# A change to a kernel

A Trainium2 kernel in raw Bass. Each change is traced through the code before it is run; then its result is given, and at the end why.

## The inputs

From the reference program:

~~~python
kernel_name = 'mk_seq_preln_d4_jaxref_r8_4e0b3b'
~~~

The reference program's inputs, by name, type and shape:

~~~text
L0_attn_x: float32 [16, 512, 128]
L0_attn_qkv_w: float32 [128, 384]
L0_attn_qkv_b: float32 [384]
L0_attn_out_w: float32 [128, 128]
L0_attn_out_b: float32 [128]
L0_attn_norm1_w: float32 [128]
L0_attn_norm2_w: float32 [128]
L0_attn_mlp_w1: float32 [128, 512]
L0_attn_mlp_b1: float32 [512]
L0_attn_mlp_w2: float32 [512, 128]
L0_attn_mlp_b2: float32 [128]
L0_ffn_W_r: float32 [128, 128]
L0_ffn_W_k: float32 [128, 128]
L0_ffn_W_v: float32 [128, 128]
L0_ffn_mu_r: float32 [128]
L0_ffn_mu_k: float32 [128]
L1_attn_Wq: float32 [128, 16, 64]
L1_attn_Wkv_down: float32 [128, 32]
L1_attn_Wk_up: float32 [32, 16, 64]
L1_attn_Wv_up: float32 [32, 16, 64]
L1_attn_Wout: float32 [16, 64, 128]
L1_ffn_router_w0: float32 [128, 32]
L1_ffn_wg0: float32 [32, 128, 64]
L1_ffn_wu0: float32 [32, 128, 64]
L1_ffn_wd0: float32 [32, 64, 128]
L1_ffn_router_w1: float32 [128, 32]
L1_ffn_wg1: float32 [32, 128, 64]
L1_ffn_wu1: float32 [32, 128, 64]
L1_ffn_wd1: float32 [32, 64, 128]
L2_attn_Wq: float32 [128, 128]
L2_attn_bq: float32 [128]
L2_attn_Wk: float32 [128, 128]
L2_attn_bk: float32 [128]
L2_attn_Wv: float32 [128, 128]
L2_attn_bv: float32 [128]
L2_attn_Wo: float32 [128, 128]
L2_attn_bo: float32 [128]
L2_ffn_router_w: float32 [8, 128]
L2_ffn_expert_weights: float32 [8, 128, 128]
L3_attn_norm_w: float32 [128]
L3_attn_in_proj_w: float32 [772, 128]
L3_attn_conv_w: float32 [512, 4]
L3_attn_conv_b: float32 [512]
L3_attn_dt_bias: float32 [4]
L3_attn_A_log: float32 [4]
L3_attn_D_param: float32 [4]
L3_attn_gate_w: float32 [256]
L3_attn_out_proj_w: float32 [128, 256]
L3_ffn_gamma1: float32 [128]
L3_ffn_Wq: float32 [128, 128]
L3_ffn_bq: float32 [128]
L3_ffn_Wdown: float32 [128, 64]
L3_ffn_bdown: float32 [64]
L3_ffn_Wup: float32 [64, 256]
L3_ffn_bup: float32 [256]
L3_ffn_Wo: float32 [128, 128]
L3_ffn_bo: float32 [128]
L3_ffn_gamma2: float32 [128]
L3_ffn_Wg: float32 [128, 8]
L3_ffn_bg: float32 [8]
L3_ffn_We: float32 [8, 128, 128]
~~~

## The kernel

This version passes the check below. Parts that the changes do not touch are left out, as marked.

~~~python
from contextlib import ExitStack
import numpy as np
import concourse.bass as bass
from concourse import mybir
ALU = mybir.AluOpType
ACT = mybir.ActivationFunctionType
AX = mybir.AxisListType.X
F32 = mybir.dt.float32
BF16 = mybir.dt.bfloat16
U32 = mybir.dt.uint32
SEQS, T, D = 16, 512, 128
TAPS = 4
PAD = TAPS - 1
P = 128
NT = T // P
PAIR = (0, 1)
H = 16
DH = D // H
HG = 4
LAT = 32
HD1 = 64
NE1, HID = 32, 64
NE2 = 8
DI, NH3, HP3, NS3 = 256, 4, 64, 128
NEG = -1e30
# ... lines 26 to 32 stand in the diff
        def pair_sb(name, shape, dt=F32):
            return [sb(f"{name}{q}", shape, dt) for q in PAIR]
        resident = [name for name in dram if name not in SETUP_ONLY]
        W = {name: sb("w_" + name, list(dram[name].shape), dram[name].dtype)[:] for name in resident}
# ... lines 37 to 44 left out
        B = pair_sb("b", [P, NT, D])
        HR = pair_sb("hres", [P, NT, D])
        F = pair_sb("f", [P, PAD + T])
# ... lines 48 to 54 left out
        NMAX = [sb(f"nmax{i}", [P, HG]) for i in range(4)]
        PR = [sb(f"prob{i}", [P, T]) for i in range(3)]
        PT = [sb(f"probt{i}", [P, NT, P]) for i in range(3)]
        def cut(q, at, *shape):
            n = int(np.prod(shape))
            assert at + n <= 7168
            v = arena[q][:, at:at + n]
            names = " ".join("abc"[:len(shape)])
            kw = {k: s for k, s in zip("abc", shape)}
            return v.rearrange(f"p ({names}) -> p {names}", **kw) if len(shape) > 1 else v
        bank = [ctx.enter_context(nc.psum_tensor(f"bank{i}", [P, 512], F32)) for i in range(8)]
        def pb(q, b):
            return bank[4 * q + b][:]
        def pb3(q, b, n=4):
            return bank[4 * q + b][:].rearrange("p (t d) -> p t d", t=n)
        at = 0
# ... lines 71 to 82 left out
        with nc.Block() as block:
            @block.sync
            def _(sp):
                for name, ap in dram.items():
                    sp.dma_start(W[name], ap).then_inc(setup["weights_loaded"], 16)
                sp.wait_ge(setup["weights_loaded"], 16 * len(dram))
# ... lines 89 to 95 left out
            def _(pe):
                pe.wait_ge(setup["weights_loaded"], 16 * len(dram))
                for h in range(H):
                    o, c = HD1 * (h % 2), h // 2
                    last = pe.matmul(bank[h % 2][:, (h // 2) * LAT:(h // 2 + 1) * LAT], W["l1_wq_t"][o:o + HD1, c],
                                     W["l1_wk_t"][o:o + HD1, c], start=True, stop=True)
                for h in range(H):
                    o, c, g, j = HD1 * (h % 2), h // 2, h // HG, h % HG
                    last = pe.matmul(bank[2 + h % 2][LAT * g:LAT * (g + 1), j * P:(j + 1) * P],
                                     W["l1_wv_t"][o:o + HD1, c], W["l1_wout"][o:o + HD1, c],
                                     start=True, stop=True)
                last.then_inc(setup["absorbed"], 1)
            @block.vector
            def _(dve):
# ... lines 110 to 113 left out
                for j in range(HG):
                    dve.tensor_copy(absorbed_o[:, j], bank[2 + j % 2][:, j * P:(j + 1) * P])
                dve.tensor_scalar(one_minus_mu[:], W["l0f_mu"], -1.0, 1.0, ALU.mult, ALU.add)
                dve.tensor_tensor(taps_in[:], W["l3_cw"], W["l3_win"][:, DI:DI + 4 * P].unsqueeze(1).broadcast_to(
                    [P, TAPS, 4 * P]), ALU.mult)
                dve.wait_ge(setup["exp_a"], 1)
                dve.tensor_scalar(neg_a[:], neg_a[:], -1.0, None, ALU.mult)
            @block.scalar
# ... lines 122 to 127 stand in the diff
                 for q in PAIR]
        l0_tmp = [cut(q, 6768, 2, H * (DH + 1)) for q in PAIR]
        l0_rec = PR[2][:]
        l0_y = [[B[q][:].rearrange("p t d -> p (t d)"), PR[q][:], cut(q, 1024, T), cut(q, 3712, T)] for q in PAIR]
        VAT = [VA[q][:, 0:NT * H * (DH + 1)].rearrange("p (t h c) -> p t h c", t=NT, h=H) for q in PAIR]
        l0_gelu = [cut(q, 0, 4, T) for q in PAIR]
# ... lines 134 to 142 stand in the diff
        at_y = [[t[q][:].rearrange("p t d -> p (t d)") for t in (A, B, HR)] + [cut(q, 6656, T)] for q in PAIR]
        mo_lg = [cut(q, 0, 8, NE1) for q in PAIR]
# ... lines 145 to 152 left out
        mo_ct = [cut(q, 1632, 512) for q in PAIR]
# ... lines 154 to 157 left out
        mo_fb = [cut(q, 2656, 2, T) for q in PAIR]
# ... lines 159 to 174 left out
        sg = Signals()
# ... lines 176 to 179 left out
        with nc.Fori(0, SEQS // 2) as pair:
            for first, last in PARTS:
                sg = Signals()
                with nc.Block(no_gpsimd_drain=True) as block:
                    @block.sync
                    def _(sp):
# ... lines 186 to 191 stand in the diff
                            sp.dma_start(dst, X[q][:]).then_inc(sg["x_stored"], 16)
                        if last == LAYERS:
                            sp.wait_ge(sg["x_stored"], 32)
                    @block.gpsimd
                    def _(pool):
                        n = 0
                        for layer in range(first, last):
                            for kind in norms_of_layer[layer]:
                                for q in PAIR:
# ... lines 201 to 207 left out
                                    pool.wait_ge(sg["var_eps"], n + 1)
                                    pool.tensor_tensor(RS[q][:], VE[q][:], minus_half[:],
# ... lines 210 to 224 stand in the diff
                        norm = [0]
                        counts = {}
                        def done(ins):
                            chain[0] += 1
                            ins.then_inc(sg["dve_order"], 1)
                            dve.wait_ge(sg["dve_order"], chain[0])
                        def rstd():
                            norm[0] += 1
                            dve.wait_ge(sg["rstd_ready"], norm[0])
# ... lines 234 to 257 left out
                        def attention(tag):
                            for n, unit, block, ended in STEPS:
# ... lines 260 to 268 left out
                                if block is not None and not on_act(block[0]):
# ... lines 270 to 273 left out
                                    dve.tensor_copy(PT[b % 3][:].rearrange("p t d -> p (t d)"),
                                                    bank[3 + b % 2][:]).then_inc(sg[tag + "_probt_dve"], 1)
                                if block is not None and block[1:] == (0, 0):
                                    c = block[0] // len(BLOCKS)
                                    dve.wait_ge(sg[tag + "_exp"], len(UNITS) * (c + 1))
# ... lines 279 to 287 left out
                        def l0_attention():
# ... lines 289 to 296 left out
                            for q in PAIR:
                                dve.memset(l0_st[q][:, :, :, H * (DH + 1):], 0.0)
                                for half in range(2):
                                    dve.wait_ge(sg["l0_kv_mm"], 2 * q + half + 1)
                                    kv = pb3(q, 2 + half, 2)
                                    bias = W["l0_bkv"].unsqueeze(1)
                                    dve.tensor_tensor(B[q][:, 2 * half:2 * half + 2], kv[:, :, 0:D],
                                                      bias[:, :, 0:D].broadcast_to([P, 2, D]), ALU.add)
                                    for u in range(2):
                                        i = dve.tensor_tensor(VAT[q][:, 2 * half + u, :, 0:DH],
                                                              kv[:, u, D:2 * D].rearrange("p (h c) -> p h c", h=H),
                                                              W["l0_bkv"][:, D:2 * D].rearrange("p (h c) -> p h c", h=H),
                                                              ALU.add)
                                    done(i)
                                for t in range(NT):
                                    for s in range(2):
                                        i = dve.tensor_scalar(l0_kcs[q][:, t, s], B[q][:, t], 0.0,
# ... lines 314 to 320 stand in the diff
                                    dve.wait_ge(sg["l0_state_mm"], (NT - 1) * q + c + 1)
                                    s_ps = pb(q, c)[:, 0:2 * H * (DH + 1)].rearrange("p (s c) -> p s c", s=2)
                                    bd = W["l0_diag"].unsqueeze(1).broadcast_to([P, 2, H * (DH + 1)])
                                    st = l0_st[q][:, :, :, 0:H * (DH + 1)]
# ... lines 325 to 330 left out
                            def divide(c):
                                q, j = divmod(c, HG)
                                dve.wait_ge(sg["l0_norm_mm"], c + 1)
                                dve.tensor_scalar(l0_rec, bank[7][:], 1e-6, None, ALU.add).then_inc(sg["l0_norm"], 1)
# ... lines 335 to 362 left out
                        def l0_channel_mix():
# ... lines 364 to 367 left out
                            for q in PAIR:
                                dve.wait_ge(sg["c_f"], q + 1)
                                for s in range(2):
                                    done(dve.tensor_scalar(l0_qcs[q][:, s], F[q][:, PAD - 1:PAD - 1 + T], one_minus_mu[:, s:s + 1], None,
                                                           ALU.mult))
                                    dve.scalar_tensor_tensor(l0_qcs[q][:, s], F[q][:, PAD:], W["l0f_mu"][:, s:s + 1],
                                                             l0_qcs[q][:, s], ALU.mult, ALU.add).then_inc(sg["c_x"], 1)
# ... lines 375 to 425 left out
                        def thirds(c, c3, ready):
                            done(dve.tensor_copy(c3[:, :, 0], c))
                            done(dve.tensor_tensor(c, c, c3[:, :, 0], ALU.subtract))
                            done(dve.tensor_copy(c3[:, :, 1], c))
                            done(dve.tensor_tensor(c, c, c3[:, :, 1], ALU.subtract))
                            dve.tensor_copy(c3[:, :, 2], c).then_inc(sg[ready], 1)
                        def l1_moe():
# ... lines 433 to 444 left out
                            for q in PAIR:
                                for n in range(NE1):
# ... lines 447 to 453 left out
                                    dve.tensor_tensor(mo_h[k % 3], mo_h[k % 3], bank[4 + k % 2][:],
                                                      ALU.mult).then_inc(sg["m_h"], 1)
                            for q in PAIR:
                                dve.wait_ge(sg["m_back_mm"], q + 1)
                                done(dve.tensor_tensor(X[q][:], X[q][:], pb3(q, 0), ALU.add))
                        def l2_attention():
                            for q in PAIR:
                                layernorm_stats(q)
# ... lines 462 to 472 stand in the diff
                                    [P, NT, D]), ALU.add).then_inc(sg["l2_v"], 1)
                            attention("l2")
                            for q in PAIR:
                                done(dve.tensor_tensor(X[q][:], X[q][:],
# ... lines 477 to 490 stand in the diff
                            for q in PAIR:
                                layernorm_apply(q, "n_a")
                            for q in PAIR:
                                lg = mo_lg[q][:, 0:NT, 0:NE2]
                                dve.wait_ge(sg["n_logits_mm"], q + 1)
                                done(dve.tensor_copy(lg, pb(q, 1)[:, 0:NT * NE2].rearrange("p (t e) -> p t e", t=NT)))
                                idx, w = top2(q, lg, NE2, NT, True)
# ... lines 498 to 508 left out
                                done(dve.tensor_tensor(X[q][:], X[q][:], t3.unsqueeze(2).broadcast_to([P, NT, D]),
                                                       ALU.add))
                                c = mo_c[q][:, 0:NT, 0:NE2]
# ... lines 512 to 521 stand in the diff
                                layernorm_stats(q)
                            for q in PAIR:
                                layernorm_apply(q, None)
                                rms_stats(q, A[q][:], B[q][:])
                            for q in PAIR:
                                rms_apply(q, A[q], B[q], "l3_b")
# ... lines 528 to 607 left out
                        def l3_ffn():
# ... lines 609 to 657 left out
                            for q in PAIR:
# ... lines 659 to 661 left out
                                done(dve.tensor_tensor(lg, pb(q, 1)[:, 0:NT * NE2].rearrange("p (t e) -> p t e", t=NT),
                                                       W["l3f_bg"].unsqueeze(1).broadcast_to([P, NT, NE2]), ALU.add))
                                done(dve.tensor_reduce(red, lg, AX, ALU.max))
                                dve.tensor_tensor(lg, lg, red.unsqueeze(2).broadcast_to([P, NT, NE2]),
                                                  ALU.subtract).then_inc(sg["f_gate"], 1)
                                dve.wait_ge(sg["f_gexp"], q + 1)
                                done(dve.tensor_reduce(red, lg, AX, ALU.add))
                                done(dve.reciprocal(red, red))
# ... lines 670 to 679 stand in the diff
                            layer()
                        if last == LAYERS:
                            dve.engine_nop().then_inc(sg["layers_done"], 2)
                    @block.scalar
                    def _(act):
                        top = [0]
                        def to_f(q, wait, n, ready, scale=1.0, b=0):
                            act.wait_ge(sg[wait], n)
                            act.activation(F[q][:, PAD:], pb(q, b), ACT.Copy, scale=scale).then_inc(sg[ready], 1)
                        def attention(tag):
                            for n, unit, block, ended in STEPS:
                                if unit is not None:
# ... lines 692 to 699 left out
                                    for u, g in enumerate(heads):
                                        e = act.activation(at_pr[k % len(at_pr)][:, u * w:(u + 1) * w],
                                                           bank[k % 3][:, u * w:(u + 1) * w], ACT.Exp,
                                                           bias=NMAX[k % 4][:, u:u + 1],
                                                           accum_out=at_sum[:, c % 2, HG * i + g:HG * i + g + 1])
                                    e.then_inc(sg[tag + "_exp"], 1)
                                if block is not None and on_act(block[0]):
# ... lines 707 to 710 left out
                                    act.activation(PT[b % 3][:].rearrange("p t d -> p (t d)"), bank[3 + b % 2][:],
                                                   ACT.Copy).then_inc(sg[tag + "_probt_act"], 1)
# ... lines 713 to 723 left out
                        def l0_attention():
                            for q in PAIR:
# ... lines 726 to 735 stand in the diff
                                    act.wait_ge(sg["l0_av"], NT * (c - 1))
                                    act.activation(l0_y[(c - 2) // HG][(c - 2) % HG], bank[5 + c % 2][:], ACT.Copy
                                                   ).then_inc(sg["l0_y"], 1)
                                if c < QUARTETS:
                                    q, j = divmod(c, HG)
# ... lines 741 to 747 stand in the diff
                            for q in PAIR:
                                for m in range(4):
                                    act.wait_ge(sg["l0_up_mm"], 4 * q + m + 1)
                                    act.activation(l0_gelu[q][:, m], pb(q, 2 + m % 2), ACT.Gelu_apprx_tanh,
                                                   bias=W["l0_b1"][:, m:m + 1]).then_inc(sg["l0_gelu"], 1)
                        def l0_channel_mix():
                            for q in PAIR:
                                to_f(q, "c_turn", q + 1, "c_f")
                            for q in PAIR:
                                act.wait_ge(sg["c_k_mm"], q + 1)
                                act.activation(l0_gelu[q][:, 0], pb(q, 2), ACT.Relu).then_inc(sg["c_relu"], 1)
                            for q in PAIR:
                                act.wait_ge(sg["c_r_mm"], q + 1)
                                act.activation(B[q][:], pb3(q, 3), ACT.Tanh, scale=0.5).then_inc(sg["c_tanh"], 1)
# ... lines 762 to 770 left out
                        def l1_moe():
# ... lines 772 to 775 left out
                            for q in PAIR:
                                for g in range(2):
                                    act.wait_ge(sg["m_ct_mm"], 2 * q + g + 1)
                                    act.activation(mo_ct[q].bitcast(BF16)[0:96, g * T:(g + 1) * T],
                                                   pb(q, 2 + g).bitcast(BF16)[0:96, 0:T], ACT.Copy).then_inc(sg["m_ct"], 1)
                            for q in PAIR:
                                for n in range(NE1):
# ... lines 783 to 786 left out
                                    act.activation(mo_silu[k % 3], bank[k % 2][:], ACT.Silu).then_inc(sg["m_silu"], 1)
                            for q in PAIR:
                                act.wait_ge(sg["m_down"], NE1 * (q + 1))
                                act.activation(mo_acc[q], bank[6 + q][:], ACT.Copy).then_inc(sg["m_acc"], 1)
# ... lines 791 to 794 left out
                        def small_ct(q, tag):
                            act.wait_ge(sg[tag + "_ct_mm"], q + 1)
                            act.activation(mo_ct[q].bitcast(BF16)[0:24, 0:T], pb(q, 2).bitcast(BF16)[0:24, 0:T],
                                           ACT.Copy).then_inc(sg[tag + "_ct"], 1)
# ... lines 799 to 805 left out
                        def l3_mamba():
# ... lines 807 to 811 left out
                            for q in PAIR:
                                act.wait_ge(sg["l3_expdt"], q + 1)
                                act.activation(ma_sm[q][:, 1], ma_sm[q][:, 10], ACT.Ln, bias=1.0).then_inc(sg["l3_ln"], 1)
                            for q in PAIR:
                                for c in range(4):
                                    act.wait_ge(sg["l3_xb_mm"], 4 * q + c + 1)
                                    act.activation(ma_xc[q][:, c], pb(q, c % 2), ACT.Silu,
                                                   bias=W["l3_cb"][:, c:c + 1]).then_inc(sg["l3_xc"], 1)
                            for q in PAIR:
                                for half in range(2):
                                    act.wait_ge(sg["l3_z_mm"], 2 * q + half + 1)
# ... lines 823 to 843 left out
                        def l3_ffn():
                            for q in PAIR:
                                to_f(q, "f_turn", q + 1, "f_f", W["l3f_g1"][:, 0:1])
                            for q in PAIR:
                                act.wait_ge(sg["f_down_mm"], q + 1)
                                act.activation(ht_dt[q][0:64], pb(q, 0)[0:64], ACT.Identity,
                                               bias=W["l3f_bd"][0:64, 0:1]).then_inc(sg["f_dt"], 1)
                            for q in PAIR:
                                act.wait_ge(sg["f_sc"], q + 1)
                                act.activation(ht_sc[q], ht_sc[q], ACT.Exp, scale=DH ** -0.5).then_inc(sg["f_exp"], 1)
# ... lines 854 to 867 left out
                    def _(pe):
                        def turn(q, src, wait, n, ready, b=0):
# ... lines 870 to 884 left out
                        def attention(tag, scores, values):
                            last = None
                            for n, unit, block, ended in STEPS:
                                if unit is not None:
# ... lines 889 to 898 left out
                                    pe.matmul(s[:, :, P * i:], ident_b,
                                              W["mask_b"].unsqueeze(1).broadcast_to([P, len(heads), P]), start=False,
                                              stop=True, skip_group_check=True).then_inc(sg[tag + "_scores"], 1)
                                if block is not None:
                                    b, i, m = block
                                    c = b // len(BLOCKS)
                                    pe.wait_ge(sg[tag + "_exp"], len(UNITS) * c + last_unit_of(i) + 1)
# ... lines 906 to 913 left out
                                if last is not None:
# ... lines 915 to 920 left out
                                    for g in range(HG):
                                        ins = pe.matmul(bank[5 + c % 2][32 * g:32 * (g + 1), P * i:P * (i + 1)],
                                                        values(q, m, HG * g + j), PT[b % 3][:, g],
                                                        start=(i == NT - 1 and m == 0), stop=(m == i),
                                                        skip_group_check=True)
                                    ins.then_inc(sg[tag + "_av"], 1)
                                last = block
# ... lines 928 to 938 left out
                        def l0_attention():
# ... lines 940 to 954 left out
                            for q in PAIR:
                                pe.wait_ge(sg["l0_kcs"], q + 1)
                                pe.wait_ge(sg["l0_q"], q + 1)
# ... lines 958 to 964 left out
                            pe.wait_ge(sg["l0_qcs"], 2)
                            units = NT * QUARTETS
                            for n in range(units + 3):
                                if n < units:
                                    (q, j), c = divmod(n // NT, HG), n % NT
                                    tok = slice(c * P, (c + 1) * P)
                                    if n >= 3:
                                        pe.wait_ge(sg["l0_probt"], n - 2)
# ... lines 973 to 980 stand in the diff
                                    c4, c = divmod(m, NT)
                                    q, j = divmod(c4, HG)
                                    tok = slice(c * P, (c + 1) * P)
# ... lines 984 to 986 left out
                                    out_of = [bank[5 + c4 % 2][32 * g:32 * (g + 1), tok] for g in range(HG)]
# ... lines 988 to 1004 left out
                            for q in PAIR:
                                pe.wait_ge(sg["l0_ctx"], HG * (q + 1))
                                for t in range(NT):
                                    for j in range(HG):
                                        i = pe.matmul(pb3(q, 1)[:, t], l0_y[q][j][:, t * P:(t + 1) * P],
                                                      W["l0_wo4"][:, j], start=(j == 0), stop=(j == HG - 1),
                                                      skip_group_check=True)
# ... lines 1012 to 1021 left out
                            for q in PAIR:
                                pe.wait_ge(sg["l0_gelu"], 4 * (q + 1))
                                for t in range(NT):
                                    for m in range(4):
                                        i = pe.matmul(pb3(q, 1)[:, t], l0_gelu[q][:, m, t * P:(t + 1) * P],
                                                      W["l0_w2"][:, m], start=(m == 0), stop=(m == 3),
                                                      skip_group_check=True)
# ... lines 1029 to 1046 left out
                        def l1_attention():
# ... lines 1048 to 1065 left out
                            for q in PAIR:
                                pe.wait_ge(sg["l1_y"], 2 * HG)
                                for t in range(NT):
                                    for j in range(HG):
                                        i = pe.matmul(pb3(q, 2)[:, t], at_y[q][j][:, t * P:(t + 1) * P],
                                                      absorbed_o[:, j], start=(j == 0), stop=(j == HG - 1),
                                                      skip_group_check=True)
                                i.then_inc(sg["l1_out_mm"], 1)
                        def l1_moe():
# ... lines 1075 to 1088 left out
                            for q in PAIR:
                                for n in range(NE1 + 2):
# ... lines 1091 to 1104 left out
                                    if n >= 2:
                                        k = q * NE1 + n - 2
                                        pe.wait_ge(sg["m_h"], k + 1)
                                        pe.matmul(bank[6 + q][:], W["mo_wd"][:, (n - 2) * P:(n - 1) * P], mo_h[k % 3],
                                                  start=(n == 2), stop=(n == NE1 + 1),
                                                  skip_group_check=True).then_inc(sg["m_down"], 1)
# ... lines 1111 to 1115 left out
                        def l2_attention():
                            for q in PAIR:
                                turn(q, A[q], "l2_a", q + 1, "l2_turn", b=3)
                            for q in PAIR:
                                pe.wait_ge(sg["l2_f"], q + 1)
                                for s, w in enumerate(("l2_wk", "l2_wq")):
                                    pe.matmul(pb(q, s), W[w], F[q][:, PAD:], start=True,
                                              stop=True).then_inc(sg["l2_qk_mm"], 1)
# ... lines 1124 to 1133 stand in the diff
                            for q in PAIR:
                                pe.wait_ge(sg["l2_y"], 2 * HG)
                                for t in range(NT):
                                    for j in range(HG):
                                        i = pe.matmul(pb3(q, 1)[:, t], at_y[q][j][:, t * P:(t + 1) * P],
# ... lines 1139 to 1162 stand in the diff
                            for t in range(NT):
                                i = pe.transpose(pb(q, 2).bitcast(BF16)[0:24, t * P:(t + 1) * P], c3[:, t], ident_b)
                            i.then_inc(sg[tag + "_ct_mm"], 1)
                        def l2_moe():
                            for q in PAIR:
                                turn(q, A[q], "n_a", q + 1, "n_turn")
                            for q in PAIR:
                                pe.wait_ge(sg["n_f"], q + 1)
# ... lines 1171 to 1179 stand in the diff
                            for q in PAIR:
                                pe.wait_ge(sg["l3_f"], q + 1)
# ... lines 1182 to 1214 left out
                            for t in range(NT):
                                tok = slice(t * P, (t + 1) * P)
                                for q in PAIR:
# ... lines 1218 to 1229 left out
                                    pe.matmul(pb(q, 0), ident_b, W["mask_tb"].unsqueeze(1).broadcast_to([P, NH3, P]),
                                              start=False, stop=True,
                                              skip_group_check=True).then_inc(sg["l3_decay_mm"], 1)
# ... lines 1233 to 1270 left out
                        def l3_ffn():
                            for q in PAIR:
                                turn(q, B[q], "f_b", q + 1, "f_turn")
                            for q in PAIR:
# ... lines 1275 to 1279 left out
                                for t in range(NT):
                                    o = pb3(q, 2 + t // 2, 2)[:, t % 2]
                                    pe.matmul(o, ht_dt[q][0:64, t * P:(t + 1) * P], W["l3f_wup"], start=True, stop=False,
                                              skip_group_check=True)
                                    pe.matmul(o, W["ones"][0:1, :], W["l3f_bup"], start=False, stop=True,
                                              skip_group_check=True).then_inc(sg["f_kv_mm"], 1)
# ... lines 1286 to 1290 left out
                            for q in PAIR:
                                turn(q, B[q], "f_b2", q + 1, "f_turn3")
                            for q in PAIR:
                                pe.wait_ge(sg["f_f3"], q + 1)
# ... lines 1295 to 1303 stand in the diff
                numbers = sorted(s.num for s in pool_of_signals)
                assert numbers == list(range(numbers[0], numbers[-1] + 1)), numbers
                nc.vector.sem_clear(range(numbers[0], numbers[-1] + 1))
                nc.all_engine_barrier()
UNITS = ([(3, (g,)) for g in range(HG)] + [(2, (g,)) for g in range(HG)] + [(1, (0, 1)), (1, (2, 3)), (0, (0, 1, 2, 3))])
BLOCKS = [(i, m) for i in (3, 2, 1, 0) for m in range(i + 1)]
QUARTETS = len(PAIR) * HG
# ... lines 1311 to 1318 left out
def steps():
    out, b, n, ended = [], 0, 0, None
    units, blocks = len(UNITS) * QUARTETS, len(BLOCKS) * QUARTETS
    while b < blocks or ended is not None:
        unit = (n,) + UNITS[n % len(UNITS)] if n < units else None
        i, m = BLOCKS[b % len(BLOCKS)]
        ready = b < blocks and len(UNITS) * (b // len(BLOCKS)) + last_unit_of(i) + 2 <= n
        out.append((n, unit, (b, i, m) if ready else None, ended))
        ended = b // len(BLOCKS) if ready and (i, m) == BLOCKS[-1] else None
# ... lines 1328 to 1333 stand in the diff
def tables():
    f4 = np.float32
    bf = mybir.dt.np(BF16)
    pos = np.arange(T, dtype=np.float64)
    cs = np.stack([np.cos(np.pi / 2 * pos / T), np.sin(np.pi / 2 * pos / T)])
# ... lines 1339 to 1367 left out
    sel8 = np.zeros((3, NE2, NE2, P))
# ... lines 1369 to 1372 left out
def kernel(**inputs):
# ... lines 1374 to 1426 left out
    a["l3f_bup"] = g["L3_ffn_bup"].reshape(H, 2, DH).transpose(1, 0, 2).reshape(1, 2 * D)
    a["l3f_wo"], a["l3f_bo"] = g["L3_ffn_Wo"], rows(g["L3_ffn_bo"])
    a["l3f_wg"], a["l3f_bg"] = g["L3_ffn_Wg"], rows(g["L3_ffn_bg"])
    a["l3f_we"] = g["L3_ffn_We"].transpose(1, 0, 2).reshape(D, -1)
    a = {k: np.ascontiguousarray(v) for k, v in a.items()}
    nc = bacc.Bacc("TRN2", target_bir_lowering=False, num_devices=1)
    dram = {k: nc.dram_tensor(k, v.shape, mybir.dt.from_np(v.dtype), kind="ExternalInput").ap() for k, v in a.items()}
# ... lines 1434 to 1439 stand in the diff
~~~

## The check

Each version is built for the chip and then run in the instruction-level simulator with its race detector on. The run must end, and the outputs must be finite and agree with the reference within bounds. A version can fail by a data race, a semaphore race, a deadlock, NaN or inf, wrong values, a read of memory that it has not written, or a refusal by the build. The simulator fills memory that was never written with NaN and refuses most reads of bytes that still belong to an earlier tile.

## Change 1, to the kernel above

~~~diff
--- before.py
+++ after.py
@@ -26,7 +26,7 @@
 LAYERS = 8
 PARTS = ((0, 4), (4, 8))
 L2_ATTENTION = 4
-def program(nc, dram, x_in, out):
+def program(nc, dram, x_in, out, scratch):
     with ExitStack() as ctx:
         def sb(name, shape, dt=F32):
             return ctx.enter_context(nc.sbuf_tensor(name, shape, dt))
@@ -122,6 +122,8 @@
             def _(act):
                 act.wait_ge(setup["weights_loaded"], 16 * len(dram))
                 act.activation(neg_a[:], W["l3_alog"], ACT.Exp).then_inc(setup["exp_a"], 1)
+        l0_q, l0_k = ([cut(q, T * i, T) for q in PAIR] for i in range(2))
+        l0_km = [[cut(c, 1664 + T * g, T) for g in range(HG)] for c in range(2)]
         l0_kcs = [cut(q, 3712, NT, 2, P) for q in PAIR]
         l0_qcs = [cut(q, 4736, 2, T) for q in PAIR]
         l0_st = [cut(q, 5760, (NT - 1) * 2 * (H * (DH + 1) + 24)).rearrange("p (c s d) -> p c s d", c=NT - 1, s=2)
@@ -134,9 +136,12 @@
         at_q = [cut(q, 0, HG, T) for q in PAIR]
         at_lm = [cut(q, 2048, HG, T) for q in PAIR]
         at_lv = [cut(q, 4096, NT, LAT) for q in PAIR]
-        at_q2, at_k2 = ([cut(q, T * i, T) for q in PAIR] for i in range(2))
-        at_va = [cut(q, 1024, NT, D + 24) for q in PAIR]
-        at_km = [[cut(c, 1664 + T * g, T) for g in range(HG)] for c in range(2)]
+        at_va = [cut(q, 0, NT, D + 24) for q in PAIR]
+        at_kq = [(B[q][:].rearrange("p t d -> p (t d)"), HR[q][:].rearrange("p t d -> p (t d)")) for q in PAIR]
+        at_parts = [cut(q, 608, 2 * 3 * T // 2).bitcast(BF16).rearrange("p (o r t) -> p o r t", o=2, r=3)
+                    for q in PAIR]
+        at_stack = [cut(half, 2160, 2 * HG * T // 2).bitcast(BF16).rearrange("p (o g t) -> p o g t", o=2, g=HG)
+                    for half in range(2)]
         at_pr = [PR[i][:] for i in range(3)] + [cut(q, 4736 + T * i, T) for q in PAIR for i in range(3)]
         at_sum = cut(0, 6272, 2, NT * HG)
         at_rec = cut(0, 6304, NT * HG)
@@ -186,6 +191,26 @@
                         for q in PAIR if first == 0 else ():
                             src = x_in[bass.ds(pair, 1), q].rearrange("b (t p) d -> p (b t) d", p=P)
                             sp.dma_start(X[q][:], src).then_inc(sg[f"x_loaded{q}"], 16)
+                        for q in PAIR if first <= L2_ATTENTION < last else ():
+                            for o in range(2):
+                                sp.wait_ge(sg["l2_parts"], 2 * q + o + 1)
+                                for r in range(3):
+                                    sp.dma_start(scratch[q, o, :, r], at_parts[q][:, o, r]
+                                                 ).then_inc(sg[f"l2_written{q}"], 16)
+                            sp.wait_ge(sg[f"l2_written{q}"], 6 * 16)
+                            for half in range(2):
+                                if q == 0:
+                                    sp.wait_ge(sg["l2_pads"], 4)
+                                else:
+                                    sp.wait_ge(sg["l2_scores"], len(UNITS) * 2 * (half + 1))
+                                for r in range(2):
+                                    for n, parts in enumerate(PRODUCTS):
+                                        for o in range(2):
+                                            src = scratch[q, o].rearrange("(g j) r d t -> g j r d t", j=HG)
+                                            row = 64 * r + DH * n
+                                            sp.dma_start(at_stack[half][row:row + DH, o],
+                                                         src[:, 2 * half + r, parts[o]].rearrange("g d t -> d g t")
+                                                         ).then_inc(sg[f"l2_stacked{q}{half}"], 16)
                         for q in PAIR if last == LAYERS else ():
                             dst = out[bass.ds(pair, 1), q].rearrange("b (t p) d -> p (b t) d", p=P)
                             sp.wait_ge(sg["layers_done"], q + 1)
@@ -210,15 +235,11 @@
                                                        ALU.pow).then_inc(sg["rstd_ready"], 1)
                                     n += 1
                             if layer == L2_ATTENTION:
-                                for c in range(QUARTETS):
-                                    q, j = divmod(c, HG)
-                                    pool.wait_ge(sg["l2_qk"], 2 * q + 1)
-                                    if c >= 2:
-                                        pool.wait_ge(sg["l2_scores"], len(UNITS) * (c - 1))
-                                    for g in range(HG):
-                                        h = HG * g + j
-                                        pool.tensor_scalar(at_km[c % 2][g], at_k2[q], W["of_head"][:, h:h + 1], None,
-                                                           ALU.mult).then_inc(sg["l2_km"], 1)
+                                pool.wait_ge(sg["rstd_ready"], n)
+                                for m in range(4):
+                                    row = 32 + 64 * (m % 2)
+                                    pool.memset(at_stack[m // 2][row:row + 32], 0.0).then_inc(sg["l2_pads"], 1)
+                                    pool.wait_ge(sg["l2_pads"], m + 1)
                     @block.vector
                     def _(dve):
                         chain = [0]
@@ -314,7 +335,7 @@
                                                               W["l0_cs_tok"][:, s, t:t + 1], ALU.max, ALU.mult)
                                 i.then_inc(sg["l0_kcs"], 1)
                                 dve.wait_ge(sg["l0_q"], q + 1)
-                                dve.tensor_tensor(l0_qcs[q], at_q2[q].unsqueeze(1).broadcast_to([P, 2, T]),
+                                dve.tensor_tensor(l0_qcs[q], l0_q[q].unsqueeze(1).broadcast_to([P, 2, T]),
                                                   W["l0_cs_feat"], ALU.mult).then_inc(sg["l0_qcs"], 1)
                             for q in PAIR:
                                 for c in range(NT - 1):
@@ -462,11 +483,11 @@
                             for q in PAIR:
                                 layernorm_apply(q, "l2_a")
                             for q in PAIR:
-                                for s, (dst, bias, table) in enumerate(((at_k2, "l2_bk", "l2_rope_k"),
-                                                                        (at_q2, "l2_bq", "l2_rope_q"))):
+                                for s, (bias, table) in enumerate((("l2_bk", "l2_rope_k"), ("l2_bq", "l2_rope_q"))):
                                     dve.wait_ge(sg["l2_qk_mm"], 2 * q + s + 1)
-                                    dve.scalar_tensor_tensor(dst[q], pb(q, s), W[bias], W[table],
-                                                             ALU.add, ALU.mult).then_inc(sg["l2_qk"], 1)
+                                    done(dve.scalar_tensor_tensor(at_kq[q][s], pb(q, s), W[bias], W[table],
+                                                                  ALU.add, ALU.mult))
+                                    thirds(at_kq[q][s].unsqueeze(1), at_parts[q][:, s].unsqueeze(1), "l2_parts")
                                 dve.wait_ge(sg["l2_v_mm"], q + 1)
                                 dve.memset(at_va[q][:, :, D:], 0.0)
                                 dve.tensor_tensor(at_va[q][:, :, 0:D], pb3(q, 2), W["l2_bv"].unsqueeze(1).broadcast_to(
@@ -477,14 +498,15 @@
                                                        W["l2_bo"].unsqueeze(1).broadcast_to([P, NT, D]), ALU.add))
                                 dve.wait_ge(sg["l2_out_mm"], q + 1)
                                 done(dve.tensor_tensor(X[q][:], X[q][:], pb3(q, 1), ALU.add))
-                        def dense_moe(q, tag, c):
+                        def dense_moe(tag):
                             for e in range(NE2):
-                                k = q * NE2 + e
-                                dve.wait_ge(sg[tag + "_weights"], k + 1)
-                                if e >= 2:
-                                    dve.wait_ge(sg[tag + "_up"], k - 1)
-                                dve.tensor_tensor(mo_fb[q][:, e % 2], F[q][:, PAD:], pb(q, 1 + e % 2),
-                                                  ALU.mult).then_inc(sg[tag + "_fb"], 1)
+                                for q in PAIR:
+                                    k = 2 * e + q
+                                    dve.wait_ge(sg[tag + "_weights"], k + 1)
+                                    if e >= 2:
+                                        dve.wait_ge(sg[tag + "_up"], k - 3)
+                                    dve.tensor_tensor(mo_fb[q][:, e % 2], F[q][:, PAD:], pb(q, 1 + e % 2),
+                                                      ALU.mult).then_inc(sg[tag + "_fb"], 1)
                         def l2_moe():
                             for q in PAIR:
                                 layernorm_stats(q)
@@ -512,10 +534,9 @@
                                 onehots(q, c, mo_t[q][:, 0:NT, 0:NE2], idx, w0, w1, NE2, NT)
                                 thirds(c, mo_c3[q][:, 0:NT * 12].bitcast(BF16).rearrange("p (g s e) -> p g s e", s=3, e=NE2),
                                        "n_c3")
-                            for q in PAIR:
-                                dense_moe(q, "n", None)
-                            for q in PAIR:
-                                dve.wait_ge(sg["n_up"], NE2 * (q + 1))
+                            dense_moe("n")
+                            for q in PAIR:
+                                dve.wait_ge(sg["n_up"], 2 * NE2 - 1 + q)
                                 done(dve.tensor_tensor(X[q][:], X[q][:], pb3(q, 3), ALU.add))
                         def l3_mamba():
                             for q in PAIR:
@@ -670,10 +691,9 @@
                                 done(dve.tensor_tensor(lg, lg, red.unsqueeze(2).broadcast_to([P, NT, NE2]), ALU.mult))
                                 thirds(lg, mo_c3[q][:, 0:NT * 12].bitcast(BF16).rearrange("p (g s e) -> p g s e", s=3, e=NE2),
                                        "f_c3")
-                            for q in PAIR:
-                                dense_moe(q, "f", None)
-                            for q in PAIR:
-                                dve.wait_ge(sg["f_up"], NE2 * (q + 1))
+                            dense_moe("f")
+                            for q in PAIR:
+                                dve.wait_ge(sg["f_up"], 2 * NE2 - 1 + q)
                                 done(dve.tensor_tensor(X[q][:], X[q][:], pb3(q, 3), ALU.add))
                         for layer in (l0_attention, l0_channel_mix, l1_attention, l1_moe, l2_attention, l2_moe,
                                       l3_mamba, l3_ffn)[first:last]:
@@ -726,10 +746,10 @@
                                 to_f(q, "l0_turn", q + 1, "l0_f", W["l0_n1"][:, 0:1])
                             for q in PAIR:
                                 act.wait_ge(sg["l0_k_mm"], q + 1)
-                                act.activation(at_k2[q], pb(q, 0), ACT.Relu, bias=W["l0_bk"][:, 0:1]
+                                act.activation(l0_k[q], pb(q, 0), ACT.Relu, bias=W["l0_bk"][:, 0:1]
                                                ).then_inc(sg["l0_k"], 1)
                                 act.wait_ge(sg["l0_q_mm"], q + 1)
-                                act.activation(at_q2[q], pb(q, 1), ACT.Relu, bias=W["l0_bq"][:, 0:1]
+                                act.activation(l0_q[q], pb(q, 1), ACT.Relu, bias=W["l0_bq"][:, 0:1]
                                                ).then_inc(sg["l0_q"], 1)
                             for c in range(QUARTETS + 2):
                                 if c >= 2:
@@ -741,7 +761,7 @@
                                     act.wait_ge(sg["l0_k"], q + 1)
                                     for g in range(HG):
                                         h = HG * g + j
-                                        act.activation(at_km[c % 2][g], at_k2[q], ACT.Copy,
+                                        act.activation(l0_km[c % 2][g], l0_k[q], ACT.Copy,
                                                        scale=W["of_head"][:, h:h + 1]).then_inc(sg["l0_km"], 1)
                             for q in PAIR:
                                 to_f(q, "l0_turn3", q + 1, "l0_f3", W["l0_n2"][:, 0:1])
@@ -973,8 +993,8 @@
                                     for g in range(HG):
                                         if c == 0:
                                             pe.wait_ge(sg["l0_km"], n + g + 1)
-                                        i = pe.matmul(bank[n % 3][:, g * P:(g + 1) * P], at_km[n // NT % 2][g][:, tok],
-                                                      at_q2[q][:, tok], start=True, stop=True)
+                                        i = pe.matmul(bank[n % 3][:, g * P:(g + 1) * P], l0_km[n // NT % 2][g][:, tok],
+                                                      l0_q[q][:, tok], start=True, stop=True)
                                     i.then_inc(sg["l0_scores"], 1)
                                 if 2 <= n < units + 2:
                                     m = n - 2
@@ -1124,10 +1144,11 @@
                                 tokens_by(q, 2, W["l2_wv"], D).then_inc(sg["l2_v_mm"], 1)
                             pe.wait_ge(sg["l2_v"], 2)
                             def scores(q, i, h):
-                                c, g = HG * q + h % HG, h // HG
+                                half, r, g = h % HG // 2, h % 2, h // HG
                                 if i == NT - 1:
-                                    pe.wait_ge(sg["l2_km"], HG * c + g + 1)
-                                return at_q2[q][:, P * i:P * (i + 1)], at_km[c % 2][g][:, 0:P * (i + 1)]
+                                    pe.wait_ge(sg[f"l2_stacked{q}{half}"], 16 * STACK_LOADS)
+                                stack = at_stack[half][64 * r:64 * (r + 1)]
+                                return stack[:, 1, g, P * i:P * (i + 1)], stack[:, 0, g, 0:P * (i + 1)]
                             def values(q, m, h):
                                 return at_va[q][:, m, DH * h:DH * h + 32]
                             attention("l2", scores, values)
@@ -1139,24 +1160,25 @@
                                                       W["l2_wo4"][:, j], start=(j == 0), stop=(j == HG - 1),
                                                       skip_group_check=True)
                                 i.then_inc(sg["l2_out_mm"], 1)
-                        def gated_experts(q, tag, weights):
-                            acc = pb3(q, 3)
+                        def gated_experts(tag, weights):
                             for e in range(NE2 + 1):
-                                if e < NE2:
-                                    k = q * NE2 + e
-                                    if e >= 2:
+                                for q in PAIR:
+                                    k = 2 * e + q
+                                    if e < NE2:
+                                        if e == 0:
+                                            pe.wait_ge(sg[tag + "_ct"], q + 1)
+                                        if e >= 2:
+                                            pe.wait_ge(sg[tag + "_fb"], k - 3)
+                                        pe.matmul(pb(q, 1 + e % 2), W["sel8"][:, e * P:(e + 1) * P],
+                                                  mo_ct[q].bitcast(BF16)[0:24, 0:T], start=True,
+                                                  stop=True).then_inc(sg[tag + "_weights"], 1)
+                                    if e >= 1:
                                         pe.wait_ge(sg[tag + "_fb"], k - 1)
-                                    pe.matmul(pb(q, 1 + e % 2), W["sel8"][:, e * P:(e + 1) * P],
-                                              mo_ct[q].bitcast(BF16)[0:24, 0:T], start=True,
-                                              stop=True).then_inc(sg[tag + "_weights"], 1)
-                                if e >= 1:
-                                    k = q * NE2 + e - 1
-                                    pe.wait_ge(sg[tag + "_fb"], k + 1)
-                                    for t in range(NT):
-                                        i = pe.matmul(acc[:, t], mo_fb[q][:, (e - 1) % 2, t * P:(t + 1) * P],
-                                                      weights[:, (e - 1) * P:e * P], start=(e == 1 and t == 0),
-                                                      stop=(e == NE2), skip_group_check=True)
-                                    i.then_inc(sg[tag + "_up"], 1)
+                                        for t in range(NT):
+                                            i = pe.matmul(pb3(q, 3)[:, t], mo_fb[q][:, (e - 1) % 2, t * P:(t + 1) * P],
+                                                          weights[:, (e - 1) * P:e * P], start=(e == 1 and t == 0),
+                                                          stop=(e == NE2), skip_group_check=True)
+                                        i.then_inc(sg[tag + "_up"], 1)
                         def small_turn(q, tag):
                             pe.wait_ge(sg[tag + "_c3"], q + 1)
                             c3 = mo_c3[q][:, 0:NT * 12].bitcast(BF16).rearrange("p (g e) -> p g e", e=24)
@@ -1171,9 +1193,7 @@
                                 tokens_by(q, 1, W["l2f_router"], NE2).then_inc(sg["n_logits_mm"], 1)
                             for q in PAIR:
                                 small_turn(q, "n")
-                            for q in PAIR:
-                                pe.wait_ge(sg["n_ct"], q + 1)
-                                gated_experts(q, "n", W["l2f_we"])
+                            gated_experts("n", W["l2f_we"])
                         def l3_mamba():
                             for q in PAIR:
                                 turn(q, B[q], "l3_b", q + 1, "l3_turn_b")
@@ -1295,9 +1315,7 @@
                                 tokens_by(q, 1, W["l3f_wg"], NE2).then_inc(sg["f_gate_mm"], 1)
                             for q in PAIR:
                                 small_turn(q, "f")
-                            for q in PAIR:
-                                pe.wait_ge(sg["f_ct"], q + 1)
-                                gated_experts(q, "f", W["l3f_we"])
+                            gated_experts("f", W["l3f_we"])
                         for layer in (l0_attention, l0_channel_mix, l1_attention, l1_moe, l2_attention, l2_moe,
                                       l3_mamba, l3_ffn)[first:last]:
                             layer()
@@ -1328,6 +1346,8 @@
         b, n = b + ready, n + 1
     return out
 STEPS = steps()
+PRODUCTS = ((0, 0), (1, 0), (0, 1), (1, 1), (2, 0), (0, 2))
+STACK_LOADS = 2 * len(PRODUCTS) * 2
 SETUP_ONLY = ("l3_cw", "l1_wq_t", "l1_wk_t", "l1_wv_t", "l1_wout")
 def on_act(b):
     return b % 5 == 2
@@ -1434,6 +1454,7 @@
     x = np.ascontiguousarray(g["L0_attn_x"]).reshape(SEQS // 2, 2, T, D)
     x_in = nc.dram_tensor("x_in", x.shape, F32, kind="ExternalInput").ap()
     out = nc.dram_tensor("x_out", x.shape, F32, kind="ExternalOutput").ap()
-    program(nc, dram, x_in, out)
+    scratch = nc.dram_tensor("scratch", (2, 2, H, 3, DH, T), BF16).ap()
+    program(nc, dram, x_in, out, scratch)
     a["x_in"] = x
     return run(nc, [a], core_ids=[0]).results[0]["x_out"].reshape(SEQS, T, D)
~~~

### Trace

1. Hunks in order.
   - `program` gains `scratch`.
   - `l0_q`, `l0_k`, `l0_km` are new names.
   - `at_va` moves to offset 0. `at_kq` sits over `B`/`HR`. `at_parts` is at 608 and `at_stack` at 2160.
   - SP gains the scratch writes and stack loads, with `l2_parts`, `l2_written{q}`, `l2_pads`, `l2_stacked{q}{half}`.
   - Pool drops the `at_km` products and memsets four pads.
   - The l0 code on DVE, ACT and PE takes the renamed buffers.
   - DVE l2 writes K and Q to `at_kq`, then calls `thirds` into `at_parts`.
   - `dense_moe` and `gated_experts` interleave the pair, `k = 2 * e + q`. The final waits become `2 * NE2 - 1 + q`.
   - PE `scores` reads `at_stack` with K = 64.
   - `PRODUCTS`, `STACK_LOADS` and the DRAM `scratch` are added.

2. l0 names. `l0_q` is offset 0 and `l0_k` is 512, as `at_q2`, `at_k2` were. `l0_km` is 1664 + 512g, as `at_km` was. All printed l0 uses are renamed, so the bytes are unchanged.

3. Arena layout in l2, in fp32 words:
   - `at_va` 4*152 = 608, so 0..608.
   - `at_parts` 2*3*512/2 = 1536, so 608..2144.
   - `at_stack` 2*4*512/2 = 2048, so 2160..4208.
   - `at_pr` 4736..6272, `at_sum` 6272..6304, `at_rec` 6304..6320, the fourth `at_y` 6656..7168.

   Nothing overlaps. The last value slice is 120..152, its last 24 columns being the zeroed ones.

4. Is there a leftover reader when Pool starts its memsets? `L2_ATTENTION = 4` is the first layer of part (4, 8), in its own `nc.Block`, so l1_moe's arena users belong to the earlier block. Pool also waits `rstd_ready` at n, met by its own pow instructions after DVE's `stats_ready`. No cycle arises, since DVE's statistics need nothing from the pads.

5. Pads. m = 0..3 give rows 32, 96 of half 0, then 32, 96 of half 1, each 32 partitions. SP waits `l2_pads` 4 before the q = 0 loads. The loads write rows 64r + 8n for n = 0..5, that is 48 rows of each 64. Rows 32..47 are written over after the memset, and 48..63 stay zero. The q = 1 loads leave 48..63 alone. Every byte PE reads is written, across both o, four g and 512 columns.

6. DVE production. `done(dve.scalar_tensor_tensor(at_kq[q][s], ...))` waits before `thirds`. In `thirds`, c is [P,1,512] and `c3[:, :, 0]` of [P,1,3,512] is [P,1,512]. The dependent operations are wrapped in `done`, and the last copy increments `l2_parts`. Counts are 1, 2 for q = 0 and 3, 4 for q = 1, matching `2 * q + o + 1`.

7. Can `at_y` overwrite `B` or `HR` while `at_kq` is still read? `at_y` values come from `_av` matmuls, which need scores, stack loads, scratch and `l2_parts`. The last read of `at_kq` precedes that increment. PE transposes `A`, not `B`/`HR`, so the early write does not disturb `turn`. What the norm helpers keep in `B`/`HR` is left out.

8. Scratch. Three DMAs per o give 6*16 = 96 on `l2_written{q}`, and SP waits for all 96 before any read. The Trainium skill says queue order does not order two DMAs and that the full completion count is what shows data landed. Here the full total is awaited and no partial count is used. All three r and both o are written, so no scratch byte is read unwritten. The destination `scratch[q, o, :, r]` is [16, 8, 512] and the source is [128, 512]. Element counts and order agree (128 = 16*8). Whether the builder wants equal shapes is not shown, so this stays a small open risk.

9. Stack loads. `src[:, 2 * half + r, parts[o]]` is [g, d, t], turned to [8, 4, 512], and the destination is [8, 4, 512] with partitions in dim 0. Loads per (q, half): 2*6*2 = 24. `STACK_LOADS = 2 * 6 * 2` = 24, so PE awaits 384, exactly the total.

10. Reuse for q = 1. `UNITS` has 4+4+2+1 = 11 entries. Half 0 holds j = 0, 1, so q = 0 is done with it after 22 scores, and half 1 after 44. The waits are 22 and 44. `_scores` is attached to the mask matmul, and the Trainium skill says matmuls finish in program order, so the reads of the stack are over.

11. Deadlock? PE reaches unit 44, the first of q = 1, and waits `l2_stacked10`. SP needs `l2_parts` 3, 4 (DVE issued them before attention) and 22 scores, already given. For unit 66, the wait on `l2_stacked11` needs 44 scores. Units with i < 3 follow i = 3 of the same quartet, so they are covered. SP's store waits come after these loops. The order closes.

12. Operands of `scores`. h = 4g + j gives half = j//2 and r = j%2, matching the load's 2*half + r. lhsT is Q (o = 1), [64, 128], and rhs is K (o = 0), up to [64, 512], both bf16, starting at partition 0 or 64. One unit uses a single r, so its head matmuls share the row group. The six products cover hi, mid and low down to second order, dropping only about 2^-24 terms, so precision stays near fp32.

13. Interleaved experts, PE. e = 0: weights k = 0, 1 after ct 1, 2. e = 1: weights 2, then fb >= 1 and up 0; weights 3, fb >= 2, up 1. e = 2, q = 0: k = 4, fb >= 1 frees the bank of item 0; then fb >= 3 for item 2. e = 8: fb >= 15, 16, the total. DVE at k = 4 waits up >= 1, which frees `mo_fb[0][0]` from item 0. For k = 15 it waits up 12, the count of item 11 (e = 5, q = 1). All agree.

14. Final X adds: item 14 is q = 0's last, count 15; item 15 gives 16. Matches `2 * NE2 - 1 + q`. The accumulator `pb(q, 3)` starts at e = 1, t = 0, once per bank, and nothing else opens a group there. `pb(q, 2)` is rewritten at e = 1 only after ct q + 1 was awaited. Both orders hold for tags n and f.

15. Next pair iteration: scratch is rewritten by SP a whole Fori trip later, after PE consumed all stack loads and the blocks ended. The Pool memset comes in a later block too. This is ordered.

16. Weighing: no fault was found in the printed lines. The riskiest access is the q = 1 reload of `at_stack`, closed by `sp.wait_ge(sg["l2_scores"], len(UNITS) * 2 * (half + 1))`. What remains open is builder acceptance of the unequal DMA shapes and of the added signals, whose pool size is left out. A pass is forecast.

Verdict before the run: it passes the check (chance of passing: 84 in 100).

### Result

The version passed the check.

## Why change 1 passed

A near version failed with a data race:

~~~text
RaceCondition: Serialization hazard (Pool instruction with Q7 core 2 writing SBUF partitions 32-47 then Pool instruction with Q7 core 0 writing SBUF partitions 32-47): the earlier instruction is Pool instruction #38 and engine Pool is only synchronized with Pool instructions through #37 when the current instruction issues; two Q7 cores both reading, or both writing, the same 16 SBUF partitions at the same time can corrupt data and hang the Pool engine (seen on trn2 hardware). Make the Pool engine wait for the earlier instruction's completion before it issues the current one.
Earlier instruction:
[cut]
~~~

From that version to this one:

~~~diff
--- before.py
+++ after.py
@@ -236,7 +236,9 @@
                                     n += 1
                             if layer == L2_ATTENTION:
-                                for stack in at_stack:
-                                    for row in (32, 96):
-                                        pool.memset(stack[row:row + 32], 0.0).then_inc(sg["l2_pads"], 1)
+                                pool.wait_ge(sg["rstd_ready"], n)
+                                for m in range(4):
+                                    row = 32 + 64 * (m % 2)
+                                    pool.memset(at_stack[m // 2][row:row + 32], 0.0).then_inc(sg["l2_pads"], 1)
+                                    pool.wait_ge(sg["l2_pads"], m + 1)
                     @block.vector
                     def _(dve):
~~~

The easiest place to break is the Pool stream, where the pad memsets follow the rstd `pool.tensor_tensor(RS[q][:], VE[q][:], minus_half[:],`. The rule, from the message, is that two Q7 cores may not write the same 16 partitions at once unless Pool waits for the earlier instruction. The Trainium skill's GPSIMD page adds that consecutive Pool instructions are no barrier between the cores.

Cores are counted from the operand's start partition. In an instruction starting at 0, core 2 writes 32-47; in a memset starting at row 32, core 0 writes them. The near version issued the memsets with nothing between them and the power. Its message names exactly that pair of cores: #38 is likely the last power, the later instruction likely the memset of row 32.

Here `pool.wait_ge(sg["rstd_ready"], n)` holds the first memset until every power so far has completed. `pool.wait_ge(sg["l2_pads"], m + 1)` completes each memset before the next. Its last trip, value 4, completes the memset of row 96, whose partitions cores 6 and 7 write in the following layer's power. That power is also ordered without it: Pool first waits for `stats_ready`, which DVE gives only after the attention, and the attention needs stack loads that SP issues after `l2_pads` 4 (not run). The simulator pass proves nothing about the chip, though the hazard is real on trn2.

The trace in hindsight. The forecast was right, but the trace never reached the real risk. Step 4 quotes the `rstd_ready` wait only while asking about leftover readers and cycles; no step asks which Q7 core serves which partitions when a memset starts at row 32 or 96. Step 5 counts the pad rows and their coverage, not the cores.

Step 16 is false: "The riskiest access is the q = 1 reload of `at_stack`". The Pool memset after the power is riskier, as the near version's failure shows, and it is closed by the `rstd_ready` wait.

The other recounted numbers hold: 608, 2144, 4208, 96, 24 loads, 384, and waits of 22 and 44. The pass settles the doubts of steps 8 and 16: the builder took the DMA shapes and the signal pool sufficed. Step 7 left the norm helpers unseen.

To carry over. When Pool instructions with different start partitions are put next to each other, work out which Q7 core reads or writes each 16 partitions from each operand's start, and look for a Pool wait on the earlier instruction's completion, direct or through other engines, or an explicit Pool drain, before the first and after the last.
